# A change to a kernel

A Trainium2 kernel in raw Bass for eight cores. Each change is traced through the code before it is run; then its result is given, and at the end why.

## The inputs

From the reference program:

~~~python
kernel_name = 'mk_seq_postln_d1_jaxref_4096_a620c1'
def setup_inputs(seed: int = 0):
    np.random.seed(seed)
    _w = jnp.asarray
    def _L0_attn_setup():
        import jax, jax.numpy as jnp
        import numpy as np
        from jax import lax
        BLOCK_LEN = 128
        NEG_INF = -1000000000.0
        key = jax.random.key(seed)
        ks = jax.random.split(key, 8)
        N, L, Dm = (2, 8192, 4096)
        W, H, dh = (1024, 16, 64)
        s = lambda fan: 1.0 / np.sqrt(fan)
        return {'inputs': jax.random.normal(ks[0], (N, L, Dm), jnp.float32), 'conv_w': jax.random.normal(ks[1], (3, Dm, 3 * W), jnp.float32) * s(3 * Dm), 'conv_b': jnp.zeros((3 * W,), jnp.float32), 'wq': jax.random.normal(ks[2], (W, H, dh), jnp.float32) * s(W), 'bq': jnp.zeros((H, dh), jnp.float32), 'wk': jax.random.normal(ks[3], (W, H, dh), jnp.float32) * s(W), 'bk': jnp.zeros((H, dh), jnp.float32), 'wv': jax.random.normal(ks[4], (W, H, dh), jnp.float32) * s(W), 'bv': jnp.zeros((H, dh), jnp.float32), 'wo': jax.random.normal(ks[5], (H, dh, W), jnp.float32) * s(H * dh), 'bo': jnp.zeros((W,), jnp.float32), 'proj_w': jax.random.normal(ks[6], (W, Dm), jnp.float32) * s(W), 'proj_b': jnp.zeros((Dm,), jnp.float32)}
    _L0_attn_in = _L0_attn_setup()
    def _L0_ffn_setup():
        import jax, jax.numpy as jnp
        import numpy as np
        B, L, H, Dh, M = (4, 2048, 16, 256, 1024)
        D = H * Dh
        key = jax.random.key(seed)
        kx, ku, kd, kp = jax.random.split(key, 4)
        x = jax.random.normal(kx, (B, L, D), dtype=jnp.float32)
        up = jax.random.normal(ku, (H, Dh, M), dtype=jnp.float32)
        down = jax.random.normal(kd, (H, M, Dh), dtype=jnp.float32)
        perm = jax.random.permutation(kp, D)
        return {'x': x, 'up': up, 'down': down, 'perm': perm}
    _L0_ffn_in = _L0_ffn_setup()
    _d = {
        "L0_attn_inputs": _L0_attn_in["inputs"],
        "L0_attn_conv_w": _L0_attn_in["conv_w"],
        "L0_attn_conv_b": _L0_attn_in["conv_b"],
        "L0_attn_wq": _L0_attn_in["wq"],
        "L0_attn_bq": _L0_attn_in["bq"],
        "L0_attn_wk": _L0_attn_in["wk"],
        "L0_attn_bk": _L0_attn_in["bk"],
        "L0_attn_wv": _L0_attn_in["wv"],
        "L0_attn_bv": _L0_attn_in["bv"],
        "L0_attn_wo": _L0_attn_in["wo"],
        "L0_attn_bo": _L0_attn_in["bo"],
        "L0_attn_proj_w": _L0_attn_in["proj_w"],
        "L0_attn_proj_b": _L0_attn_in["proj_b"],
        "L0_ffn_up": _L0_ffn_in["up"],
        "L0_ffn_down": _L0_ffn_in["down"],
        "L0_ffn_perm": _L0_ffn_in["perm"],
    }
    _x0 = _d["L0_attn_inputs"]
    _d["L0_attn_inputs"] = jax.random.normal(jax.random.fold_in(jax.random.key(seed), 1), (1, 8192, 4096), dtype=_x0.dtype)
    del _x0
    return _d
~~~

## The kernel

This version passes the check below. Parts that the changes do not touch are left out, as marked.

~~~python
import numpy as np
import ml_dtypes
import concourse.bass as bass
import concourse.mybir as mybir
from contextlib import ExitStack
from concourse.bass_utils import run_bass_kernel_spmd
F32 = mybir.dt.float32
BF16 = mybir.dt.bfloat16
I32 = mybir.dt.int32
AF = mybir.ActivationFunctionType
ALU = mybir.AluOpType
AX = mybir.AxisListType
NCORE = 8
T = 1024
D = 4096
W = 1024
H = 16
CO = 3072
NB = 8
NG = 8
GROUPS = ([(c, g) for g in range(NG) for c in (0, 1)]
          + [(c, g) for c in range(2, 23) for g in range(NG)]
          + [(23, g) for g in (4, 5, 6, 7, 1, 2, 3, 0)])
LAST = {c: max(i for i, cg in enumerate(GROUPS) if cg[0] == c) for c in range(24)}
TAIL = len(GROUPS) - NG
EVAC0 = {LAST[c] + 2: c for c in range(23)}
EVAC1 = {LAST[c] + (3 if c else 2): c for c in range(23)}
SEMS = ['cset', 'ck', 'xst0', 'xst1', 'xst2', 'xst3', 'xst4',
        'wst0', 'wst1', 'wst2', 'wld',
        'dve_v', 'dve_t', 'dve_u', 'act_u', 'pe_u', 'act_a', 'dve_ev',
        'dve_const', 'dve_khz',
        'pe_qkv', 'act_qkv',
# ... lines 33 to 43 stand in the diff
    return fold(ap, shape)
def f32(t, o32, *shape):
    n = int(np.prod(shape))
    return fold(t[:, o32:o32 + n], shape)
def fold(ap, shape):
    if len(shape) == 1:
        return ap
    names = [f"d{i}" for i in range(len(shape))]
    return ap.rearrange("p (" + " ".join(names) + ") -> p " + " ".join(names),
                        **{n: s for n, s in zip(names, shape)})
class Mem:
    def __init__(self, nc, ent):
        self.nc = nc
        self.dram(nc)
        sb = lambda n, s, d: ent(nc.sbuf_tensor(n, s, d))
        self.c_ident = sb("c_ident", [128, 128], BF16)
        self.c_mask = sb("c_mask", [128, 128], BF16)
        self.c_perm = sb("c_perm", [128, 32], I32)
        self.c_convb = sb("c_convb", [128, 24], F32)
        self.c_bq = sb("c_bq", [128, 8], F32)
        self.c_bqs = sb("c_bqs", [128, 8], F32)
        self.c_bk = sb("c_bk", [128, 8], F32)
        self.c_bv = sb("c_bv", [128, 8], F32)
        self.c_bvb = sb("c_bvb", [128, 8], BF16)
# ... lines 68 to 83 stand in the diff
        self.wstage = f32(AR, 45056, 3, 3, 512)
        self.U = bf(AR, 49664, 2, 4, 4, 128)
        self.Uf = bf(AR, 49664, 2, 4, 512)
        self.tsum = f32(AR, 51712, 512)
        self.half = sb("half", [128, 512], F32)[:, :]
        self.qh = bf(AR1, 0, 8, 1024)
        self.khLz = f32(AR1, 4096, 4096)
        self.khHz = f32(AR1, 8192, 4096)
# ... lines 92 to 134 stand in the diff
    def dram(self, nc):
# ... lines 136 to 142 stand in the diff
        self.d_wk = ein("wk", [W, W], F32)
        self.d_wv = ein("wv", [W, W], F32)
        self.d_bq = ein("bq", [128, 8], F32)
        self.d_bk = ein("bk", [128, 8], F32)
# ... lines 147 to 171 stand in the diff
        return self.flat[:, pr * 1024:(pr + 1) * 1024]
QKV_SEQ = ([('q', m, tt) for m in range(8) for tt in range(2)]
           + [('k', m, tt) for m in range(8) for tt in range(2)]
           + [('v', b, mh) for b in range(NB) for mh in range(2)])
def tensor_prog(t, M, S):
    for i, (c, g) in enumerate(GROUPS):
        t.wait_ge(S['act_u'], i + 1)
        t.wait_ge(S['dve_u'], i + 1)
        if c < 2:
            t.wait_ge(S['dve_v'], 2 * g + 2)
        elif i == 0 or GROUPS[i - 1][0] != c:
            t.wait_ge(S['dve_ev'], 2 * (c - 1))
        for k in range(4):
            for j, u in enumerate((0, 2, 3, 1)):
                mm = t.matmul(M.bank((c % 2) * 4 + j), M.U[:, i % 2, u, k, :],
                              M.V[:, g * 4 + k, j, :],
                              start=(i % 8 == 0 and k == 0) if c > 1 else (g == 0 and k == 0),
                              stop=(i == LAST[c] and k == 3))
        mm.then_inc(S['pe_u'], 1)
    for i, (kind, a, b) in enumerate(QKV_SEQ):
        if i == 0:
            t.wait_ge(S['wld'], 16)
            t.wait_ge(S['dve_ev'], 46)
        if i == 16:
            t.wait_ge(S['wld'], 32)
        if i == 32:
            t.wait_ge(S['wld'], 48)
# ... lines 199 to 201 left out
        for k in range(8):
            if kind == 'q':
                l, r = M.wq[:, k, a * 128:(a + 1) * 128], M.qkv[:, k, b * 512:(b + 1) * 512]
            elif kind == 'k':
# ... lines 206 to 208 left out
            mm = t.matmul(M.bank(i % 2), l, r, start=(k == 0), stop=(k == 7))
        mm.then_inc(S['pe_qkv'], 1)
    for it in range(16):
# ... lines 212 to 224 left out
        for hl in range(8):
            mm = t.matmul(sc8[:, hl, :], M.c_ident[:, :], M.c_mask[:, :],
                          start=False, stop=(hl % 4 == 3))
        mm.then_inc(S['pe_sc'], 1)
# ... lines 229 to 231 left out
        for hl in range(8):
            mm = t.transpose(M.ptbank[pr][:, hl * 128:(hl + 1) * 128],
                             M.p[:, hl, :], M.c_ident[:, :])
        mm.then_inc(S['pe_tp'], 1)
# ... lines 236 to 239 left out
        for hl in range(8):
            h = hg * 8 + hl
            off = (h % 2) * 64
            mm = t.matmul(ob[off:off + 64, hl // 2, :],
                          M.vh[:, b, h * 64:(h + 1) * 64], M.pT4[:, pr, hl, :],
                          start=True, stop=True,
                          tile_position=(0, 64) if h % 2 else None)
        mm.then_inc(S['pe_o'], 1)
    t.wait_ge(S['act_o'], 16)
    t.wait_ge(S['wld'], 64)
    for mo in range(8):
        for kc in range(8):
            mm = t.matmul(M.PS[:, 1, mo:mo + 1], M.wo[:, kc, mo * 128:(mo + 1) * 128],
                          M.c_bvb[:, kc:kc + 1], start=(kc == 0), stop=(kc == 7))
    mm.then_inc(S['pe_bvwo'], 1)
    for i in range(16):
        m, tt = i // 2, i % 2
        if i == 0:
            t.wait_ge(S['dve_bvwo'], 1)
        if i >= 2:
            t.wait_ge(S['act_wo'], i - 1)
        for c in range(8):
            mm = t.matmul(M.bank(i % 2), M.wo[:, c, m * 128:(m + 1) * 128],
# ... lines 263 to 359 stand in the diff
    v.tensor_copy(M.c_bvb[:, :], M.c_bv[:, :]).then_inc(S['dve_const'], 1)
    xst = [S[f'xst{n}'] for n in range(5)]
    wst = [S[f'wst{n}'] for n in range(3)]
    def inputs(xg):
        v.wait_ge(xst[xg % 5], 16 * (xg // 5 + 1))
        e, o = M.xstage5[:, xg % 5, :, 0, :], M.xstage5[:, xg % 5, :, 1, :]
        e0, e1, o0, o1 = e[:, :, 0:512], e[:, :, 1:513], o[:, :, 0:512], o[:, :, 1:513]
        out = M.V[:, 2 * xg:2 * xg + 2, :, :]
        v.tensor_sub(out[:, :, 0, :], e0, e1)
        v.tensor_add(out[:, :, 1, :], o0, e1)
        v.tensor_sub(out[:, :, 2, :], e1, o0)
        v.tensor_sub(out[:, :, 3, :], o1, o0).then_inc(S['dve_v'], 1)
    nt = 0
    gathered = M.qkv.rearrange("p c (b r n) -> p c b r n", b=8, r=2)
    def half_out(c, sign, r, last_u):
        nonlocal nt
        ps = [M.bank((c % 2) * 4 + j) for j in range(4)]
        v.wait_ge(S['act_a'], c + 1)
        v.wait_ge(S['dve_u'], last_u)
        v.wait_ge(S['dve_ev'], 2 * c + r)
        v.scalar_tensor_tensor(M.tsum, ps[2], sign, M.half,
                               ALU.mult, ALU.add).then_inc(S['dve_t'], 1)
# ... lines 382 to 387 left out
    for i, (c, g) in enumerate(GROUPS):
# ... lines 389 to 394 left out
        if i:
            v.wait_ge(S['dve_u'], i)
# ... lines 397 to 405 left out
        v.tensor_sub(M.Uf[:, i % 2, 3, :], M.tsum, w[:, 2, :]).then_inc(S['dve_u'], 1)
# ... lines 407 to 412 left out
    v.wait_ge(S['pe_u'], TAIL + 6)
    v.memset(M.khHz[0:64, :], 0).then_inc(S['dve_khz'], 1)
    half_out(23, 0.5, 0, len(GROUPS))
    half_out(23, -0.5, 1, len(GROUPS))
    for it in range(16):
        pr = it % 2
        v.wait_ge(S['pe_sc'], it + 1)
        v.reduce_max(M.nmx[:, pr:pr + 1], M.scores(pr), axis=AX.X,
                     negate=True).then_inc(S['dve_red'], 1)
        v.wait_ge(S['act_exp'], it + 1)
        v.reduce_sum(M.ssum8, M.p, axis=AX.X).then_inc(S['dve_soft'], 1)
        v.wait_ge(S['dve_soft'], 2 * it + 1)
        v.reciprocal(M.rec8, M.ssum8).then_inc(S['dve_soft'], 1)
        v.wait_ge(S['dve_soft'], 2 * it + 2)
        for hl in range(8):
            op = v.tensor_scalar(M.p[:, hl, :], M.p[:, hl, :],
                                 M.rec8[:, hl:hl + 1], None, ALU.mult)
        op.then_inc(S['dve_p'], 1)
        v.wait_ge(S['pe_tp'], it + 1)
        if it >= 2:
            v.wait_ge(S['pe_o'], it - 1)
        v.tensor_copy(M.pT2[:, pr, :], M.ptbank[pr]).then_inc(S['dve_pt'], 1)
# ... lines 435 to 508 stand in the diff
        s.wait_ge(S['pe_u'], LAST[c] + 1)
        if c >= 1:
            s.wait_ge(S['dve_ev'], 2 * c)
        s.activation(M.half, M.bank((c % 2) * 4 + 1), AF.Identity,
                     bias=M.c_convb[:, c:c + 1], scale=0.5).then_inc(S['act_a'], 1)
    for i, (c, g) in enumerate(GROUPS):
        s.wait_ge(wst[i % 3], 16 * (i // 3 + 1))
        if i >= 2:
            s.wait_ge(S['pe_u'], i - 1)
        if i == 0:
            s.wait_ge(S['ck'], 144)
        s.activation(M.Uf[:, i % 2, 0:2, :], M.wstage[:, i % 3, 0:2, :],
                     AF.Identity).then_inc(S['act_u'], 1)
        if i in EVAC0:
            half(EVAC0[i])
    half(23)
    s.wait_ge(S['dve_const'], 2)
    for i, (kind, a, b) in enumerate(QKV_SEQ):
        bk, cols = M.bank(i % 2), slice(b * 512, (b + 1) * 512)
        s.wait_ge(S['pe_qkv'], i + 1)
        if kind == 'q':
            op = s.activation(M.qh[:, a, cols], bk, AF.Identity,
                              bias=M.c_bqs[:, a:a + 1], scale=0.125)
        elif kind == 'k':
            s.activation(M.khL[0:64, a, cols], bk[0:64, :], AF.Identity,
                         bias=M.c_bk[0:64, a:a + 1])
            op = s.activation(M.khH[64:128, a, cols], bk[64:128, :], AF.Identity,
                              bias=M.c_bk[64:128, a:a + 1])
        else:
            op = s.activation(M.vh[:, a, cols], bk, AF.Identity)
        op.then_inc(S['act_qkv'], 1)
    pf = M.p.rearrange("p a b -> p (a b)")
    for it in range(16):
        b, hg, pr = it // 2, it % 2, it % 2
        s.wait_ge(S['dve_red'], it + 1)
        if it >= 1:
            s.wait_ge(S['pe_tp'], it)
        s.activation(pf, M.scores(pr), AF.Exp,
                     bias=M.nmx[:, pr:pr + 1]).then_inc(S['act_exp'], 1)
        s.wait_ge(S['pe_o'], it + 1)
        s.activation(M.o[:, hg * 4:(hg + 1) * 4, b * 128:(b + 1) * 128],
                     M.obank(pr), AF.Identity).then_inc(S['act_o'], 1)
    s.wait_ge(S['dve_bvwo'], 1)
    for i in range(16):
        m, tt = i // 2, i % 2
# ... lines 554 to 600 stand in the diff
                     (M.c_bk, M.d_bk), (M.c_bv, M.d_bv), (M.c_bo, M.d_bo),
                     (M.c_projb, M.d_pb)]:
        g.dma_start(dst[:, :], src[:, :]).then_inc(S['ck'], 16)
    wmat = lambda d: d.ap().rearrange("(c p) m -> p c m", p=128)
    for n, (dst, src) in enumerate([(M.wq, M.d_wq), (M.wk, M.d_wk), (M.wv, M.d_wv)]):
        g.wait_ge(S['pe_u'], TAIL + 1 + n)
        if n:
            g.wait_ge(S['wld'], 16 * n)
        g.dma_start(dst, wmat(src)).then_inc(S['wld'], 16)
# ... lines 610 to 663 stand in the diff
    def inputs(xg):
        if xg >= 5:
            y.wait_ge(S['dve_v'], xg - 4)
        y.dma_start(M.xstage5[:, xg % 5, :, :, :], M.xeo[xg, :, :, :, :]).then_inc(xst[xg % 5], 16)
    for i, (c, g) in enumerate(GROUPS):
        if c < 2:
            inputs(2 * g + c)
        if i >= 3:
# ... lines 672 to 689 stand in the diff
    M = Mem(nc, es.enter_context)
    S = {n: es.enter_context(nc.semaphore(n)) for n in SEMS}
    with nc.Block() as block:
        @block.tensor
        def _(t):
            tensor_prog(t, M, S)
        @block.vector
        def _(v):
            vector_prog(v, M, S)
        @block.scalar
        def _(s):
            scalar_prog(s, M, S)
        @block.gpsimd
        def _(g):
            gpsimd_prog(g, M, S)
        @block.sync
        def _(y):
            sync_prog(y, M, S)
    return nc
def kernel(**inputs):
    x = np.ascontiguousarray(
        np.asarray(inputs["L0_attn_inputs"], np.float32).reshape(8192, D))
    gpad = np.zeros((8320, D), np.float32)
    gpad[1:8193] = x
    tok = np.arange(T).reshape(NB, 64, 2).transpose(0, 2, 1).reshape(-1)
    order = tok[:128]
    causal = order[:, None] >= order[None, :]
    mask = np.where(causal, np.float32(0.0), np.float32(-1e9))
    ident = np.eye(128, dtype=ml_dtypes.bfloat16)
    def get(n, *shape):
        return np.asarray(inputs["L0_" + n], np.float32).reshape(*shape)
    def cols(n, c):
        return np.ascontiguousarray(get(n, c, 128).T)
    common = {
        "conv_w": np.ascontiguousarray(
            get("attn_conv_w", 3, NG, 4, 128, 24, 128)[[0, 2, 1]]
            .transpose(4, 1, 3, 0, 2, 5)).reshape(24, NG, 128, 3, 512),
        "conv_b": cols("attn_conv_b", 24),
        "wq": np.ascontiguousarray(get("attn_wq", W, W)),
        "wk": np.ascontiguousarray(get("attn_wk", W, W)),
        "wv": np.ascontiguousarray(get("attn_wv", W, W)),
        "bq": cols("attn_bq", 8),
        "bk": cols("attn_bk", 8),
# ... lines 733 to 742 stand in the diff
    }
    in_maps = []
    for c in range(NCORE):
# ... lines 746 to 757 stand in the diff
~~~

## The check

Each version is built for the chip and then run in the instruction-level simulator with its race detector on. The run must end, and the outputs must be finite and agree with the reference within bounds. A version can fail by a data race, a semaphore race, a deadlock, NaN or inf, wrong values, a read of memory that it has not written, or a refusal by the build. The simulator fills memory that was never written with NaN and refuses most reads of bytes that still belong to an earlier tile.

## Change 1, to the kernel above

~~~diff
--- before.py
+++ after.py
@@ -33,11 +33,25 @@
         'pe_sc', 'dve_red', 'act_exp', 'dve_soft', 'dve_p', 'pe_tp', 'dve_pt',
         'pe_o', 'act_o',
         'pe_bvwo', 'dve_bvwo', 'pe_wo', 'act_wo',
-        'xs0', 'xs1', 'pe_pj', 'dve_s1', 'act_sq', 'pe_st', 'yst0', 'yst1',
-        'dve_ln', 'act_sd', 'pe_bc',
-        'gat0', 'gat1', 'upl0', 'upl1', 'dnl0', 'dnl1', 'sct0', 'sct1',
-        'dve_n', 'dve_yp', 'pe_up', 'act_g', 'pe_dn', 'dve_s2', 'dve_c2',
-        'pe_st2', 's2l0', 's2l1', 'dve_fs', 'dve_fin', 'out0', 'out1']
+        'pw0', 'pw1', 'pw2', 'pw3', 'xs0', 'xs1', 'xs2', 'yst0', 'yst1', 'yst2',
+        'pe_pj', 'dve_s1', 'act_sq', 'pe_st',
+        'act_fq', 'pe_fm', 'pe_fe', 'dve_f', 'act_sd',
+        'dve_n', 'dve_yp', 'pe_up', 'act_g', 'pe_dn', 'dve_s2', 'act_c', 'pe_s2',
+        'dve_lo', 'dve_lt']
+SEMS += [f'wl{n}' for n in range(9)] + [f'gat{n}' for n in range(8)]
+SEMS += [f'sct{n}' for n in range(8)]
+TASKS = [(h, 0) for h in range(H)] + [(h, 1) for h in range(H - 1, -1, -1)]
+NT = len(TASKS)
+NR = 24
+NW = 9
+WSLOT = (4, 5, 8, 0, 1, 2, 3, 6, 7)
+RELOAD = H - NW
+def wslot(t):
+    h, hf = TASKS[t]
+    if hf and h < RELOAD:
+        owner = H - 1 - (RELOAD - 1 - h)
+        return WSLOT[owner % NW], (3 if owner >= NW else 2)
+    return WSLOT[h % NW], (2 if h >= NW else 1)
 def bf(t, o32, *shape):
     n = int(np.prod(shape))
     ap = t[:, o32:o32 + n // 2].bitcast(BF16)
@@ -68,16 +82,15 @@
         self.c_bvwo = sb("c_bvwo", [128, 8], F32)
         self.c_bo = sb("c_bo", [128, 8], F32)
         self.c_projb = sb("c_projb", [128, 32], F32)
-        self.c_onesb = sb("c_onesb", [128, 1], BF16)
-        self.c_onesr = sb("c_onesr", [1, 128], F32)
-        self.c_eps = sb("c_eps", [1, 1], F32)
+        self.c_ones = sb("c_ones", [128, 64], BF16)
+        self.c_onesf = sb("c_onesf", [128, 128], F32)
+        self.c_eps = sb("c_eps", [128, 1], F32)
         AR = sb("AR", [128, 52256], F32)
         AR1 = AR[:, 0:16384]
         AR2 = AR[:, 16384:32768]
         AR3 = AR[:, 32768:45056]
         SC = AR[:, 45056:49152]
         SC2 = AR[:, 49152:50720]
-        SR = AR[:, 50720:52256]
         self.PS = ent(nc.psum_tensor("PS", [128, 8, 512], F32))
         self.V = bf(AR, 0, 32, 4, 512)
         self.xstage5 = f32(AR, 32768, 5, 2, 2, 513)
@@ -92,43 +105,33 @@
         self.khL = bf(AR1, 4096, 8, 1024)
         self.khH = bf(AR1, 8192, 8, 1024)
         self.vh = bf(AR1, 12288, 8, 1024)
-        self.s1 = f32(AR1, 0, 32, 512)
-        self.yp = f32(AR1, 0, 2, 2, 1024)
-        self.ypbf = bf(AR1, 4096, 2, 2, 1024)
-        self.hid = bf(AR1, 6144, 8, 1024)
-        self.s2h = f32(AR1, 10240, 2, 2, 1024)
-        self.sfin = f32(AR1, 0, 2, 2048)
-        self.ofin = f32(AR1, 4096, 2, 2048)
-        self.s2bf = bf(AR2, 0, 2, 2048)
-        self.sq2bf = bf(AR2, 4096, 2, 2048)
+        self.R = f32(AR, 0, NR, 2, 512)
+        self.Wring = bf(AR, 24576, NW, 4096)
+        self.Wup = bf(AR, 24576, NW, 2, 2, 1024)[:, :, 0, :, :]
+        self.Wdn = bf(AR, 24576, NW, 2, 8, 256)[:, :, 1, :, :]
+        self.yp = bf(AR, 43008, 4, 2, 512)
+        self.hid = bf(AR, 45056, 2, 8, 512)
+        self.mean = f32(AR, 49152, 2, 512)
+        self.rstd = f32(AR, 50176, 2, 512)
+        self.sstat = bf(AR, 51200, 2, 2, 512)
+        self.xstage = f32(AR, 45056, 3, 2, 512)
+        self.s1 = f32(AR, 10240, 3, 2, 512)
+        self.s1bf = bf(AR, 13312, 2, 2, 512)
+        self.sqbf = bf(AR, 14336, 2, 2, 512)
         self.wq = bf(AR2, 0, 8, 1024)
         self.wk = bf(AR2, 4096, 8, 1024)
         self.wv = bf(AR2, 8192, 8, 1024)
-        self.pw = bf(AR2, 0, 8, 4096)
+        self.pw = bf(AR2, 0, 4, 8, 1024)
         self.qkv = bf(AR3, 0, 24, 1024)
         self.o = bf(AR3, 0, 8, 1024)
         self.ao = bf(AR3, 4096, 8, 1024)
         self.wo = bf(AR3, 8192, 8, 1024)
-        self.xstage = f32(AR3, 0, 2, 4, 512)
-        self.m_rep = f32(AR3, 8192, 1024)
-        self.A_rep = f32(AR3, 9216, 1024)
-        self.m2bc = f32(AR3, 8192, 2, 512)
-        self.A2bc = f32(AR3, 9216, 2, 512)
-        self.m2rep = f32(AR3, 0, 2048)
-        self.A2rep = f32(AR3, 2048, 2048)
-        self.s1bf = bf(SC, 2048, 2, 512)
-        self.sqbf = bf(SC, 2560, 2, 512)
-        self.up_bf = bf(SC, 0, 2, 2, 1024)
-        self.dn_bf = bf(SC, 2048, 2, 8, 256)
         self.p = bf(SC2, 0, 8, 128)
         self.pT4 = bf(SC2, 512, 2, 8, 128)
         self.pT2 = bf(SC2, 512, 2, 1024)
         self.nmx = f32(SC2, 1536, 8)
         self.ssum8 = f32(SC2, 1544, 8)
         self.rec8 = f32(SC2, 1552, 8)
-        self.slotA = SR[0:1, 0:512]
-        self.slotB = SR[0:1, 512:1024]
-        self.slotC = SR[0:1, 1024:1536]
         self.flat = self.PS[:, :, :].rearrange("p b n -> p (b n)")
         self.ptbank = [self.PS[:, 4, :].bitcast(BF16),
                        self.PS[:, 7, :].bitcast(BF16)]
@@ -136,7 +139,7 @@
         def ein(n, s, d):
             return nc.dram_tensor(n, s, d, kind="ExternalInput")
         self.xeo = ein("xeo", [16, 128, 2, 2, 513], F32)
-        self.xT = ein("xT", [D, T], F32)
+        self.xT = ein("xT", [2, 16, 128, 2, 512], F32)
         self.conv_w = ein("conv_w", [24, NG, 128, 3, 512], F32)
         self.conv_b = ein("conv_b", [128, 24], F32)
         self.d_wq = ein("wq", [W, W], F32)
@@ -147,25 +150,19 @@
         self.d_bv = ein("bv", [128, 8], F32)
         self.d_wo = ein("wo", [W, W], F32)
         self.d_bo = ein("bo", [128, 8], F32)
-        self.d_pw = ein("proj_w", [W, D], F32)
+        self.d_pw = ein("proj_w", [4, 128, 8, 1024], F32)
         self.d_pb = ein("proj_b", [128, 32], F32)
-        self.d_up = ein("up", [H, 256, 1024], F32)
-        self.d_dn = ein("down", [H, 1024, 256], F32)
+        self.d_ffn = ein("ffn", [H, 128, 4096], F32)
         self.d_perm = ein("perm", [128, 32], I32)
         self.d_mask = ein("mask", [128, 128], BF16)
         self.d_ident = ein("ident", [128, 128], BF16)
-        self.out_fm = nc.dram_tensor("out_fm", [D, T], F32, kind="ExternalOutput")
-        self.y_sc = nc.dram_tensor("y_sc", [D, T], F32, kind="Internal")
-        self.s2_sc = nc.dram_tensor("s2_sc", [D, T], F32, kind="Internal")
-        rows = lambda t: t.ap().rearrange("(c p) n -> p c n", p=128)
-        self.xT_r = rows(self.xT)
-        self.y_r = rows(self.y_sc)
-        self.s2_r = rows(self.s2_sc)
-        self.out_r = rows(self.out_fm)
+        self.out = [nc.dram_tensor(f"out{n}", [D, 512], F32, kind="ExternalOutput")
+                    for n in range(2)]
+        self.y = [nc.dram_tensor(f"y{n}", [D, 512], F32, kind="Internal")
+                  for n in range(2)]
+        self.y_r = [t.ap().rearrange("(c p) n -> p c n", p=128) for t in self.y]
     def bank(self, b):
         return self.PS[:, b, :]
-    def row(self, b):
-        return self.PS[0:1, b, :]
     def obank(self, pr):
         return self.PS[:, 6 if pr else 5, :].rearrange("p (j n) -> p j n", j=4)
     def scores(self, pr):
@@ -263,97 +260,104 @@
                           M.o[:, c, tt * 512:(tt + 1) * 512],
                           start=(c == 0), stop=(c == 7))
         mm.then_inc(S['pe_wo'], 1)
-    t.wait_ge(S['wld'], 80)
+    def fin_mean(k, bank):
+        t.wait_ge(S['act_fq'], k + 1)
+        t.matmul(M.bank(bank), M.c_onesf[0:64, :], M.half[0:64, :],
+                 start=True, stop=True).then_inc(S['pe_fm'], 1)
+    def fin_sq(k, bank):
+        if bank == 7:
+            t.wait_ge(S['dve_f'], 4 * k + 1)
+        t.matmul(M.bank(bank), M.c_onesf[64:128, :], M.half[64:128, :],
+                 start=True, stop=True).then_inc(S['pe_fe'], 1)
+    def colsums(s, q, first, last):
+        for j in range(2):
+            t.matmul(M.PS[0:64, 6, :], M.c_ones[:, :], s[:, j, :],
+                     start=(first and j == 0), stop=(last and j == 1))
+        for j in range(2):
+            mm = t.matmul(M.PS[64:128, 6, :], M.c_ones[:, :], q[:, j, :],
+                          start=(first and j == 0), stop=(last and j == 1),
+                          tile_position=(0, 64))
+        return mm
+    def stats(p):
+        t.wait_ge(S['act_sq'], p + 1)
+        if p == 16:
+            t.wait_ge(S['act_fq'], 1)
+        colsums(M.s1bf[:, p % 2, :, :], M.sqbf[:, p % 2, :, :],
+                p % 16 == 0, p % 16 == 15).then_inc(S['pe_st'], 1)
     t.wait_ge(S['act_wo'], 16)
     t.wait_ge(S['cset'], 3)
-    for tt in range(2):
-        def stats(pn):
-            t.wait_ge(S['act_sq'], tt * 32 + pn + 1)
-            t.matmul(M.row(2), M.c_onesb[:, :], M.s1bf[:, pn % 2, :],
-                     start=(pn == 0), stop=(pn == 31))
-            t.matmul(M.row(3), M.c_onesb[:, :], M.sqbf[:, pn % 2, :],
-                     start=(pn == 0), stop=(pn == 31)).then_inc(S['pe_st'], 1)
-        for n in range(32):
-            fn = tt * 32 + n
-            if fn >= 2:
-                t.wait_ge(S['dve_s1'], fn - 1)
-            for k in range(8):
-                mm = t.matmul(M.bank(fn % 2), M.pw[:, k, n * 128:(n + 1) * 128],
-                              M.ao[:, k, tt * 512:(tt + 1) * 512],
-                              start=(k == 0), stop=(k == 7))
-            mm.then_inc(S['pe_pj'], 1)
-            if n >= 2:
-                stats(n - 2)
-        stats(30)
-        stats(31)
-        t.wait_ge(S['dve_ln'], 8 * tt + 6)
-        t.matmul(M.bank(4), M.c_onesr[:, :], M.slotA, start=True, stop=True)
-        t.matmul(M.bank(5), M.c_onesr[:, :], M.slotB, start=True,
-                 stop=True).then_inc(S['pe_bc'], 1)
-    upl, dnl = [S['upl0'], S['upl1']], [S['dnl0'], S['dnl1']]
-    def stats2(hs, m):
-        q, ch, tt = m // 4, (m // 2) % 2, m % 2
-        if m == 0:
-            t.wait_ge(S['dve_c2'], hs + 1)
-        src = M.s2bf if q == 0 else M.sq2bf
-        mm = t.matmul(M.row(4 + 2 * q + tt), M.c_onesb[:, :],
-                      src[:, hs % 2, ch * 1024 + tt * 512:ch * 1024 + (tt + 1) * 512],
-                      start=(hs == 0 and ch == 0), stop=(hs == H - 1 and ch == 1))
-        if m == 7:
-            mm.then_inc(S['pe_st2'], 1)
-    for h in range(H):
-        for m in range(8):
-            mf = h * 8 + m
-            if m == 0:
-                t.wait_ge(upl[h % 2], 16 * (h // 2 + 1))
-                t.wait_ge(S['dve_yp'], h + 1)
-                if h >= 1:
-                    t.wait_ge(S['dve_s2'], 2 * h)
-            if mf >= 2:
-                t.wait_ge(S['act_g'], mf - 1)
-            for tt in range(2):
+    for i in range(64):
+        hf, n = i // 32, i % 32
+        if hf == 0 and n % 8 == 0:
+            t.wait_ge(S[f'pw{n // 8}'], 16)
+        if i >= 4:
+            t.wait_ge(S['dve_s1'], i - 3)
+        for k in range(8):
+            mm = t.matmul(M.bank(i % 4), M.pw[:, n // 8, k, (n % 8) * 128:(n % 8 + 1) * 128],
+                          M.ao[:, k, hf * 512:(hf + 1) * 512],
+                          start=(k == 0), stop=(k == 7))
+        mm.then_inc(S['pe_pj'], 1)
+        if i % 2 and i >= 5:
+            stats((i - 5) // 2)
+        if i == 39:
+            fin_mean(0, 4)
+            fin_sq(0, 5)
+    def up(n):
+        slot, load = wslot(n)
+        t.wait_ge(S[f'wl{slot}'], 16 * load)
+        t.wait_ge(S['dve_yp'], n + 1)
+        if n == 0:
+            t.wait_ge(S['dve_s1'], 64)
+        for mp in range(4):
+            turn = 4 * n + mp
+            if turn >= 2:
+                t.wait_ge(S['act_g'], turn - 1)
+            for m in range(2):
+                col = (2 * mp + m) * 128
                 for kc in range(2):
-                    mm = t.matmul(M.bank((m % 2) * 2 + tt),
-                                  M.up_bf[:, h % 2, kc, m * 128:(m + 1) * 128],
-                                  M.ypbf[:, h % 2, kc, tt * 512:(tt + 1) * 512],
+                    mm = t.matmul(M.bank(2 * (turn % 2) + m),
+                                  M.Wup[:, slot, kc, col:col + 128], M.yp[:, n % 4, kc, :],
                                   start=(kc == 0), stop=(kc == 1))
             mm.then_inc(S['pe_up'], 1)
-            if h >= 1:
-                stats2(h - 1, m)
-        t.wait_ge(S['act_g'], h * 8 + 8)
-        t.wait_ge(dnl[h % 2], 16 * (h // 2 + 1))
+    def down(n):
+        slot, _ = wslot(n)
+        t.wait_ge(S['act_g'], 4 * n + 4)
+        if n == 0:
+            t.wait_ge(S['dve_f'], 3)
+        else:
+            t.wait_ge(S['dve_s2'], n)
         for dh in range(2):
-            for tt in range(2):
-                for mc in range(8):
-                    mm = t.matmul(M.bank(dh * 2 + tt),
-                                  M.dn_bf[:, h % 2, mc, dh * 128:(dh + 1) * 128],
-                                  M.hid[:, mc, tt * 512:(tt + 1) * 512],
-                                  start=(mc == 0), stop=(mc == 7))
-            mm.then_inc(S['pe_dn'], 1)
-    for m in range(8):
-        stats2(H - 1, m)
-    t.wait_ge(S['dve_s2'], 2 * H)
-    for tt in range(2):
-        t.wait_ge(S['dve_ln'], 16 + 8 * tt + 6)
-        t.matmul(M.bank(tt * 2), M.c_onesr[:, :], M.slotA, start=True, stop=True)
-        t.matmul(M.bank(tt * 2 + 1), M.c_onesr[:, :], M.slotB, start=True,
-                 stop=True).then_inc(S['pe_bc'], 1)
-def row_stats(v, M, S, k, row_s, row_q, dst_m, dst_a, bc_m, bc_a):
-    ln, n0 = S['dve_ln'], 8 * k
-    v.tensor_copy(M.slotA, row_s).then_inc(ln, 1)
-    v.tensor_copy(M.slotB, row_q).then_inc(ln, 1)
-    v.wait_ge(ln, n0 + 1)
-    v.tensor_scalar_mul(M.slotA, M.slotA, 1.0 / D).then_inc(ln, 1)
-    v.wait_ge(ln, n0 + 3)
-    v.tensor_mul(M.slotC, M.slotA, M.slotA).then_inc(ln, 1)
-    v.wait_ge(ln, n0 + 4)
-    v.scalar_tensor_tensor(M.slotB, M.slotB, 1.0 / D, M.slotC,
-                           ALU.mult, ALU.subtract).then_inc(ln, 1)
-    v.wait_ge(S['act_sd'], k + 1)
-    v.reciprocal(M.slotB, M.slotC).then_inc(ln, 1)
-    v.wait_ge(S['pe_bc'], k + 1)
-    v.tensor_copy(dst_m, bc_m).then_inc(ln, 1)
-    v.tensor_copy(dst_a, bc_a).then_inc(ln, 1)
+            for mc in range(8):
+                mm = t.matmul(M.bank(4 + dh), M.Wdn[:, slot, mc, dh * 128:(dh + 1) * 128],
+                              M.hid[:, n % 2, mc, :], start=(mc == 0), stop=(mc == 7))
+        mm.then_inc(S['pe_dn'], 1)
+    def stats2(n):
+        t.wait_ge(S['act_c'], n + 1)
+        if n % 16 == 0:
+            t.wait_ge(S['act_fq'], 2 + n // 16)
+        colsums(M.sstat[:, 0, :, :], M.sstat[:, 1, :, :],
+                n % 16 == 0, n % 16 == 15).then_inc(S['pe_s2'], 1)
+    up(0)
+    stats(30)
+    stats(31)
+    for n in range(NT):
+        if n + 1 < NT:
+            up(n + 1)
+        if n == 1:
+            fin_sq(1, 7)
+        if n == 17:
+            fin_mean(2, 7)
+        down(n)
+        if n == 0:
+            fin_mean(1, 7)
+        if n == 17:
+            fin_sq(2, 7)
+        if n >= 1:
+            stats2(n - 1)
+    stats2(NT - 1)
+    t.wait_ge(S['act_g'], 4 * NT)
+    fin_mean(3, 0)
+    fin_sq(3, 1)
 def vector_prog(v, M, S):
     v.wait_ge(S['ck'], 144)
     v.tensor_scalar_mul(M.c_bqs[:, :], M.c_bq[:, :], 0.125).then_inc(S['dve_const'], 1)
@@ -435,74 +439,83 @@
     v.wait_ge(S['pe_bvwo'], 1)
     v.scalar_tensor_tensor(M.c_bvwo[:, :], M.PS[:, 1, 0:8], 1.0, M.c_bo[:, :],
                            ALU.mult, ALU.add).then_inc(S['dve_bvwo'], 1)
-    xs = [S['xs0'], S['xs1']]
-    for tt in range(2):
-        if tt == 1:
-            v.wait_ge(S['yst0'], 16 * 8)
-            v.wait_ge(S['yst1'], 16 * 8)
-        for n in range(32):
-            fn, gi = tt * 32 + n, tt * 8 + n // 4
-            v.wait_ge(S['pe_pj'], fn + 1)
-            v.wait_ge(xs[gi % 2], 16 * (gi // 2 + 1))
-            v.scalar_tensor_tensor(M.s1[:, n, :], M.bank(fn % 2),
-                                   M.c_projb[:, n:n + 1],
-                                   M.xstage[:, (n // 4) % 2, n % 4, :],
-                                   ALU.add, ALU.add).then_inc(S['dve_s1'], 1)
-        v.wait_ge(S['pe_st'], 32 * (tt + 1))
-        row_stats(v, M, S, tt, M.row(2), M.row(3),
-                  M.m_rep[:, tt * 512:(tt + 1) * 512],
-                  M.A_rep[:, tt * 512:(tt + 1) * 512], M.bank(4), M.bank(5))
-    gat, sct = [S['gat0'], S['gat1']], [S['sct0'], S['sct1']]
-    def norm(h):
-        n0 = 4 * h
-        v.wait_ge(gat[h % 2], 32 * (h // 2 + 1))
-        if h == 0:
-            v.wait_ge(S['dve_ln'], 16)
-        if h >= 2:
-            v.wait_ge(S['pe_up'], 8 * (h - 1))
-        for j in range(2):
-            y = M.yp[:, h % 2, j, :]
-            v.tensor_sub(y, y, M.m_rep).then_inc(S['dve_n'], 1)
-            v.wait_ge(S['dve_n'], n0 + 2 * j + 1)
-            v.tensor_mul(y, y, M.A_rep).then_inc(S['dve_n'], 1)
-        v.wait_ge(S['dve_n'], n0 + 4)
-        v.tensor_copy(M.ypbf[:, h % 2, :, :], M.yp[:, h % 2, :, :]).then_inc(S['dve_yp'], 1)
-    norm(0)
-    for h in range(H):
-        if h + 1 < H:
-            norm(h + 1)
-        for dh in range(2):
-            v.wait_ge(S['pe_dn'], 2 * h + dh + 1)
-            if dh == 0 and h >= 2:
-                v.wait_ge(sct[h % 2], 32 * (h // 2))
-            v.tensor_add(M.s2h[:, h % 2, dh, :], M.flat[:, dh * 1024:(dh + 1) * 1024],
-                         M.yp[:, h % 2, dh, :]).then_inc(S['dve_s2'], 1)
-        if h >= 2:
-            v.wait_ge(S['pe_st2'], h - 1)
-        v.wait_ge(S['dve_s2'], 2 * h + 2)
-        sf = M.s2h[:, h % 2, :, :].rearrange("p a b -> p (a b)")
-        v.tensor_copy(M.s2bf[:, h % 2, :], sf)
-        v.tensor_mul(M.sq2bf[:, h % 2, :], sf, sf).then_inc(S['dve_c2'], 1)
-    for tt in range(2):
-        if tt == 0:
-            v.wait_ge(S['pe_st2'], H)
-        row_stats(v, M, S, 2 + tt, M.row(4 + tt), M.row(6 + tt),
-                  M.m2bc[:, tt, :], M.A2bc[:, tt, :],
-                  M.bank(tt * 2), M.bank(tt * 2 + 1))
-    v.wait_ge(S['dve_ln'], 32)
-    m2, A2 = M.m2bc.rearrange("p a b -> p (a b)"), M.A2bc.rearrange("p a b -> p (a b)")
-    for j in range(2):
-        v.tensor_copy(M.m2rep[:, j * 1024:(j + 1) * 1024], m2).then_inc(S['dve_fs'], 1)
-        v.tensor_copy(M.A2rep[:, j * 1024:(j + 1) * 1024], A2).then_inc(S['dve_fs'], 1)
-    v.wait_ge(S['dve_fs'], 4)
-    s2l, outs = [S['s2l0'], S['s2l1']], [S['out0'], S['out1']]
-    for q in range(16):
-        v.wait_ge(s2l[q % 2], 16 * (q // 2 + 1))
-        if q >= 2:
-            v.wait_ge(outs[q % 2], 16 * (q // 2))
-        v.tensor_sub(M.ofin[:, q % 2, :], M.sfin[:, q % 2, :], M.m2rep).then_inc(S['dve_fs'], 1)
-        v.wait_ge(S['dve_fs'], 5 + q)
-        v.tensor_mul(M.ofin[:, q % 2, :], M.ofin[:, q % 2, :], M.A2rep).then_inc(S['dve_fin'], 1)
+    two = lambda ap: ap.unsqueeze(1).broadcast_to([128, 2, 512])
+    def fin(k, bank_m, bank_e):
+        mean, rstd = M.mean[:, k % 2, :], M.rstd[:, k % 2, :]
+        v.wait_ge(S['pe_fm'], k + 1)
+        v.tensor_copy(mean, M.bank(bank_m)).then_inc(S['dve_f'], 1)
+        v.wait_ge(S['dve_f'], 4 * k + 1)
+        v.tensor_mul(rstd, mean, mean).then_inc(S['dve_f'], 1)
+        v.wait_ge(S['pe_fe'], k + 1)
+        v.wait_ge(S['dve_f'], 4 * k + 2)
+        v.tensor_sub(rstd, M.bank(bank_e), rstd).then_inc(S['dve_f'], 1)
+    def fin_rstd(k):
+        rstd = M.rstd[:, k % 2, :]
+        v.wait_ge(S['act_sd'], k + 1)
+        v.reciprocal(rstd, rstd).then_inc(S['dve_f'], 1)
+    def norm(n):
+        hf = n // 16
+        r = M.R[:, n % NR, :, :]
+        v.wait_ge(S[f'gat{n % 8}'], 32 * (n // 8 + 1))
+        v.wait_ge(S['dve_f'], 4 * hf + 4)
+        v.tensor_sub(r, r, two(M.mean[:, hf, :])).then_inc(S['dve_n'], 1)
+        v.wait_ge(S['dve_n'], 2 * n + 1)
+        v.tensor_mul(r, r, two(M.rstd[:, hf, :])).then_inc(S['dve_n'], 1)
+        if n >= 4:
+            v.wait_ge(S['pe_up'], 4 * (n - 3))
+        v.wait_ge(S['dve_n'], 2 * n + 2)
+        v.tensor_copy(M.yp[:, n % 4, :, :], r).then_inc(S['dve_yp'], 1)
+    def add(n):
+        r = M.R[:, n % NR, :, :]
+        v.wait_ge(S['pe_dn'], n + 1)
+        v.wait_ge(S['dve_yp'], n + 1)
+        v.tensor_add(r, M.PS[:, 4:6, :], r).then_inc(S['dve_s2'], 1)
+    def lnout(u):
+        hf = u // 16
+        r = M.R[:, u % NR, :, :]
+        v.wait_ge(S['act_c'], u + 1)
+        v.wait_ge(S['dve_s2'], u + 1)
+        v.wait_ge(S['dve_f'], 4 * (2 + hf) + 4)
+        v.tensor_sub(r, r, two(M.mean[:, hf, :])).then_inc(S['dve_lt'], 1)
+        v.wait_ge(S['dve_lt'], u + 1)
+        v.tensor_mul(r, r, two(M.rstd[:, hf, :])).then_inc(S['dve_lo'], 1)
+    for i in range(64):
+        p, j = i // 2, i % 2
+        v.wait_ge(S['pe_pj'], i + 1)
+        v.wait_ge(S[f'xs{p % 3}'], 16 * (p // 3 + 1))
+        if j == 0 and p >= 3:
+            v.wait_ge(S[f'yst{p % 3}'], 16 * (p // 3))
+            v.wait_ge(S['act_sq'], p - 2)
+        v.scalar_tensor_tensor(M.s1[:, p % 3, j, :], M.bank(i % 4),
+                               M.c_projb[:, i % 32:i % 32 + 1], M.xstage[:, p % 3, j, :],
+                               ALU.add, ALU.add).then_inc(S['dve_s1'], 1)
+        if i == 42:
+            fin(0, 4, 5)
+        if i == 46:
+            fin_rstd(0)
+        if i in (50, 54, 58):
+            norm((i - 50) // 4)
+    for n in range(NT):
+        if n == 17:
+            fin(2, 7, 7)
+        add(n)
+        if n == 0:
+            fin(1, 7, 7)
+        if n == 3:
+            fin_rstd(1)
+        if n == 18:
+            fin_rstd(2)
+        if n + 3 < NT:
+            norm(n + 3)
+        if n >= 19:
+            lnout(n - 19)
+    lnout(13)
+    lnout(14)
+    lnout(15)
+    fin(3, 0, 1)
+    fin_rstd(3)
+    for u in range(16, NT):
+        lnout(u)
 def scalar_prog(s, M, S):
     wst = [S[f'wst{n}'] for n in range(3)]
     def half(c):
@@ -554,47 +567,60 @@
         s.wait_ge(S['pe_wo'], i + 1)
         s.activation(M.ao[:, m, tt * 512:(tt + 1) * 512], M.bank(i % 2),
                      AF.Identity, bias=M.c_bvwo[:, m:m + 1]).then_inc(S['act_wo'], 1)
-    xs = [S['xs0'], S['xs1']]
-    def xload(tt, grp):
-        gi = tt * 8 + grp
-        if gi == 0:
-            s.wait_ge(S['pe_wo'], 16)
-        if gi >= 2:
-            s.wait_ge(S['dve_s1'], 4 * (gi - 2) + 4)
-        s.dma_start(M.xstage[:, grp % 2, :, :],
-                    M.xT_r[:, grp * 4:(grp + 1) * 4,
-                           tt * 512:(tt + 1) * 512]).then_inc(xs[gi % 2], 16)
-    for tt in range(2):
-        xload(tt, 0)
-        xload(tt, 1)
-        for n in range(32):
-            fn = tt * 32 + n
-            s.wait_ge(S['dve_s1'], fn + 1)
+    def fin_copy(k):
+        if k < 2:
+            s.wait_ge(S['pe_st'], 16 * (k + 1))
+        else:
+            s.wait_ge(S['pe_s2'], 16 * (k - 1))
+        if k >= 1:
+            s.wait_ge(S['pe_fe'], k)
+        s.activation(M.half, M.bank(6), AF.Identity,
+                     scale=1.0 / (64 * D)).then_inc(S['act_fq'], 1)
+    def fin_sqrt(k):
+        rstd = M.rstd[:, k % 2, :]
+        s.wait_ge(S['dve_f'], 4 * k + 3)
+        s.activation(rstd, rstd, AF.Sqrt, bias=M.c_eps[:, :]).then_inc(S['act_sd'], 1)
+    for p in range(32):
+        s.wait_ge(S['dve_s1'], 2 * p + 2)
+        if p >= 2:
+            s.wait_ge(S['pe_st'], p - 1)
+        s.activation(M.s1bf[:, p % 2, :, :], M.s1[:, p % 3, :, :], AF.Identity)
+        s.activation(M.sqbf[:, p % 2, :, :], M.s1[:, p % 3, :, :],
+                     AF.Square).then_inc(S['act_sq'], 1)
+        if p == 16:
+            fin_copy(0)
+        if p == 21:
+            fin_sqrt(0)
+    def gelu(n):
+        for mp in range(4):
+            s.wait_ge(S['pe_up'], 4 * n + mp + 1)
             if n >= 2:
-                s.wait_ge(S['pe_st'], tt * 32 + n - 1)
-            s.activation(M.s1bf[:, n % 2, :], M.s1[:, n, :], AF.Identity)
-            s.activation(M.sqbf[:, n % 2, :], M.s1[:, n, :],
-                         AF.Square).then_inc(S['act_sq'], 1)
-            if n % 4 == 3 and n // 4 + 2 < 8:
-                xload(tt, n // 4 + 2)
-        s.wait_ge(S['dve_ln'], 8 * tt + 5)
-        s.activation(M.slotC, M.slotB, AF.Sqrt, bias=M.c_eps[:, :]).then_inc(S['act_sd'], 1)
-    for h in range(H):
-        for m in range(8):
-            s.wait_ge(S['pe_up'], h * 8 + m + 1)
-            s.activation(M.hid[:, m, :],
-                         M.flat[:, (m % 2) * 1024:(m % 2 + 1) * 1024],
+                s.wait_ge(S['pe_dn'], n - 1)
+            s.activation(M.hid[:, n % 2, 2 * mp:2 * mp + 2, :],
+                         M.PS[:, 2 * (mp % 2):2 * (mp % 2) + 2, :],
                          AF.Gelu).then_inc(S['act_g'], 1)
-    for tt in range(2):
-        s.wait_ge(S['dve_ln'], 16 + 8 * tt + 5)
-        s.activation(M.slotC, M.slotB, AF.Sqrt, bias=M.c_eps[:, :]).then_inc(S['act_sd'], 1)
-    for q in range(1, 16, 2):
-        s.wait_ge(S['dve_fin'], q + 1)
-        s.dma_start(M.out_r[:, 2 * q:2 * q + 2, :],
-                    M.ofin[:, 1, :].rearrange("p (c n) -> p c n", c=2)).then_inc(S['out1'], 16)
+    gelu(0)
+    fin_copy(1)
+    for n in range(NT):
+        if n == 17:
+            fin_copy(2)
+        if n + 1 < NT:
+            gelu(n + 1)
+        if n == 2:
+            fin_sqrt(1)
+        if n == 18:
+            fin_sqrt(2)
+        s.wait_ge(S['dve_s2'], n + 1)
+        if n >= 1:
+            s.wait_ge(S['pe_s2'], n)
+        s.activation(M.sstat[:, 0, :, :], M.R[:, n % NR, :, :], AF.Identity)
+        s.activation(M.sstat[:, 1, :, :], M.R[:, n % NR, :, :],
+                     AF.Square).then_inc(S['act_c'], 1)
+    fin_copy(3)
+    fin_sqrt(3)
 def gpsimd_prog(g, M, S):
-    g.memset(M.c_onesb[:, :], 1.0).then_inc(S['cset'], 1)
-    g.memset(M.c_onesr[:, :], 1.0).then_inc(S['cset'], 1)
+    g.memset(M.c_ones[:, :], 1.0).then_inc(S['cset'], 1)
+    g.memset(M.c_onesf[:, :], 1.0).then_inc(S['cset'], 1)
     g.memset(M.c_eps[:, :], 1e-5).then_inc(S['cset'], 1)
     for dst, src in [(M.c_ident, M.d_ident), (M.c_mask, M.d_mask),
                      (M.c_perm, M.d_perm), (M.c_convb, M.conv_b), (M.c_bq, M.d_bq),
@@ -610,54 +636,65 @@
     g.wait_ge(S['pe_qkv'], 48)
     g.wait_ge(S['wld'], 48)
     g.dma_start(M.wo, wmat(M.d_wo)).then_inc(S['wld'], 16)
-    g.wait_ge(S['wld'], 64)
-    g.dma_start(M.pw.rearrange("p c (u n) -> p c u n", u=2),
-                M.d_pw.ap().rearrange("(c p) (u n) -> p c u n", p=128,
-                                      u=2)).then_inc(S['wld'], 16)
-    gat, upl = [S['gat0'], S['gat1']], [S['upl0'], S['upl1']]
-    dnl, sct = [S['dnl0'], S['dnl1']], [S['sct0'], S['sct1']]
-    g.wait_ge(S['yst0'], 16 * 16)
-    g.wait_ge(S['yst1'], 16 * 16)
-    g.wait_ge(S['pe_st'], 64)
-    def loads(h):
-        if h >= 2:
-            g.wait_ge(S['dve_s2'], 2 * (h - 1))
+    for n in range(4):
+        g.dma_start(M.pw[:, n, :, :], M.d_pw[n, :, :, :]).then_inc(S[f'pw{n}'], 16)
+    def weights(n):
+        slot, _ = wslot(n)
+        g.dma_start(M.Wring[:, slot, :], M.d_ffn[TASKS[n][0], :, :]).then_inc(S[f'wl{slot}'], 16)
+    def gather(n):
+        h, hf = TASKS[n]
+        if n >= 8:
+            g.wait_ge(S['dve_yp'], n - 7)
+        if n >= NR:
+            g.wait_ge(S[f'sct{(n - NR) % 8}'], 32 * ((n - NR) // 8 + 1))
         for j in range(2):
             g.indirect_dma_start(
-                M.yp[:, h % 2, j, :], None, M.y_sc[:, :],
+                M.R[:, n % NR, j, :], None, M.y[hf][:, :],
                 bass.IndirectOffsetOnAxis(ap=M.c_perm[:, 2 * h + j:2 * h + j + 1], axis=0)
-            ).then_inc(gat[h % 2], 16)
-        if h >= 2:
-            g.wait_ge(S['pe_up'], 8 * (h - 1))
-        g.dma_start(M.up_bf[:, h % 2, :, :],
-                    M.d_up.ap()[h].rearrange("(c p) m -> p c m", p=128)).then_inc(upl[h % 2], 16)
-        if h >= 2:
-            g.wait_ge(S['pe_dn'], 2 * (h - 1))
-        g.dma_start(M.dn_bf[:, h % 2, :, :],
-                    M.d_dn.ap()[h].rearrange("(c p) m -> p c m", p=128)).then_inc(dnl[h % 2], 16)
-    def scatter(h):
-        g.wait_ge(S['dve_s2'], 2 * h + 2)
+            ).then_inc(S[f'gat{n % 8}'], 16)
+    def scatter(u):
+        h, hf = TASKS[u]
+        g.wait_ge(S['dve_lo'], u + 1)
+        if u >= 8:
+            g.wait_ge(S[f'sct{u % 8}'], 32 * (u // 8))
         for j in range(2):
             g.indirect_dma_start(
-                M.s2_sc[:, :],
+                M.out[hf][:, :],
                 bass.IndirectOffsetOnAxis(ap=M.c_perm[:, 2 * h + j:2 * h + j + 1], axis=0),
-                M.s2h[:, h % 2, j, :], None).then_inc(sct[h % 2], 16)
-    loads(0)
-    loads(1)
-    for h in range(H):
-        if h >= 1:
-            scatter(h - 1)
-        if h + 2 < H:
-            loads(h + 2)
-    scatter(H - 1)
-    s2l = [S['s2l0'], S['s2l1']]
-    g.wait_ge(sct[0], 32 * 8)
-    g.wait_ge(sct[1], 32 * 8)
-    for q in range(16):
-        if q >= 2:
-            g.wait_ge(S['dve_fin'], q - 1)
-        g.dma_start(M.sfin[:, q % 2, :].rearrange("p (c n) -> p c n", c=2),
-                    M.s2_r[:, 2 * q:2 * q + 2, :]).then_inc(s2l[q % 2], 16)
+                M.R[:, u % NR, j, :], None).then_inc(S[f'sct{u % 8}'], 16)
+    g.wait_ge(S['pe_wo'], 16)
+    weights(0)
+    weights(1)
+    weights(2)
+    for n in range(3):
+        g.wait_ge(S[f'yst{n}'], 16 * (6 if n == 0 else 5))
+    for n in range(8):
+        gather(n)
+    g.wait_ge(S['pe_pj'], 56)
+    weights(3)
+    weights(4)
+    g.wait_ge(S['pe_pj'], 64)
+    for n in range(5, 9):
+        weights(n)
+    for n in range(3):
+        g.wait_ge(S[f'yst{n}'], 16 * (11 if n < 2 else 10))
+    g.wait_ge(S['pe_st'], 32)
+    for n in range(NT):
+        g.wait_ge(S['pe_dn'], n + 1)
+        if n + NW < H:
+            weights(n + NW)
+        if n >= 16 and n - 16 < RELOAD:
+            weights(n + NW)
+        if n + 8 < NT and n < 16:
+            gather(n + 8)
+        if n >= 19:
+            scatter(n - 19)
+        if 20 <= n and n + 4 < NT:
+            gather(n + 4)
+    for u in range(13, NT):
+        scatter(u)
+    for n in range(8):
+        g.wait_ge(S[f'sct{n}'], 32 * 4)
 def sync_prog(y, M, S):
     xst = [S[f'xst{n}'] for n in range(5)]
     wst = [S[f'wst{n}'] for n in range(3)]
@@ -672,18 +709,22 @@
             y.wait_ge(S['act_u'], i - 2)
             y.wait_ge(S['dve_u'], i - 2)
         y.dma_start(M.wstage[:, i % 3, :, :], M.conv_w[c, g, :, :, :]).then_inc(wst[i % 3], 16)
-    yst = [S['yst0'], S['yst1']]
-    for tt in range(2):
-        for n in range(1, 32, 2):
-            y.wait_ge(S['dve_s1'], tt * 32 + n + 1)
-            y.dma_start(M.y_r[:, n - 1:n + 1, tt * 512:(tt + 1) * 512],
-                        M.s1[:, n - 1:n + 1, :]).then_inc(yst[(n // 2) % 2], 16)
-    for q in range(0, 16, 2):
-        y.wait_ge(S['dve_fin'], q + 1)
-        y.dma_start(M.out_r[:, 2 * q:2 * q + 2, :],
-                    M.ofin[:, 0, :].rearrange("p (c n) -> p c n", c=2)).then_inc(S['out0'], 16)
-    y.wait_ge(S['out0'], 16 * 8)
-    y.wait_ge(S['out1'], 16 * 8)
+    def residual(p):
+        if p >= 3:
+            y.wait_ge(S['dve_s1'], 2 * (p - 2))
+        y.dma_start(M.xstage[:, p % 3, :, :],
+                    M.xT[p // 16, p % 16, :, :, :]).then_inc(S[f'xs{p % 3}'], 16)
+    y.wait_ge(S['act_u'], len(GROUPS))
+    y.wait_ge(S['dve_u'], len(GROUPS))
+    for p in range(3):
+        residual(p)
+    for p in range(32):
+        if p + 3 < 32:
+            residual(p + 3)
+        y.wait_ge(S['dve_s1'], 2 * p + 2)
+        c = 2 * (p % 16)
+        y.dma_start(M.y_r[p // 16][:, c:c + 2, :],
+                    M.s1[:, p % 3, :, :]).then_inc(S[f'yst{p % 3}'], 16)
 def build_nc():
     nc = bass.Bass("TRN2", target_bir_lowering=False)
     es = ExitStack()
@@ -733,10 +774,13 @@
         "bv": cols("attn_bv", 8),
         "wo": np.ascontiguousarray(get("attn_wo", W, W)),
         "bo": cols("attn_bo", 8),
-        "proj_w": np.ascontiguousarray(get("attn_proj_w", W, D)),
+        "proj_w": np.ascontiguousarray(
+            get("attn_proj_w", 8, 128, 4, 1024).transpose(2, 1, 0, 3)),
         "proj_b": cols("attn_proj_b", 32),
-        "up": np.ascontiguousarray(get("ffn_up", H, 256, 1024)),
-        "down": np.ascontiguousarray(get("ffn_down", H, 1024, 256)),
+        "ffn": np.ascontiguousarray(np.concatenate(
+            [get("ffn_up", H, 2, 128, 1024).transpose(0, 2, 1, 3).reshape(H, 128, 2048),
+             get("ffn_down", H, 8, 128, 256).transpose(0, 2, 1, 3).reshape(H, 128, 2048)],
+            axis=2)),
         "perm": np.ascontiguousarray(np.asarray(inputs["L0_ffn_perm"], np.int32).reshape(32, 128).T),
         "mask": mask.astype(ml_dtypes.bfloat16),
         "ident": ident,
@@ -746,12 +790,13 @@
         m = dict(common)
         xc = gpad[c * T:c * T + 1026].reshape(513, 2, 16, 2, 128)
         m["xeo"] = np.ascontiguousarray(xc.transpose(2, 4, 3, 1, 0))
-        m["xT"] = np.ascontiguousarray(x[c * T + tok].T)
+        xt = x[c * T + tok].reshape(2, 512, 16, 2, 128)
+        m["xT"] = np.ascontiguousarray(xt.transpose(0, 2, 4, 3, 1))
         in_maps.append(m)
     nc = build_nc()
     res = run_bass_kernel_spmd(nc, in_maps, core_ids=list(range(NCORE)))
-    parts = [res.results[c]["out_fm"] for c in range(NCORE)]
     full = np.empty((8192, D), np.float32)
     for c in range(NCORE):
-        full[c * T + tok] = parts[c].T
+        for n in range(2):
+            full[c * T + tok[n * 512:(n + 1) * 512]] = res.results[c][f"out{n}"].T
     return full.reshape(1, 8192, D)
~~~

### Trace

1. Hunks in order.
 - SEMS and helpers: new `pw*`, `xs2`, `yst2`, `wl0..8`, `gat0..7`, `sct0..7`, `TASKS` (32), `wslot`.
 - Mem: `c_ones`, `c_onesf`, `c_eps` resized; the late-phase AR views are redrawn.
 - dram: `xT`, `proj_w`, `ffn` are repacked; `out0/1` and `y0/1` replace full-width tensors.
 - Tensor: projection over banks 0-3, sums in bank 6, final matmuls in 4, 5, 7, 0, 1; `up`/`down` per half.
 - Vector: `fin`, `norm`, `add`, `lnout`. Scalar: `fin_copy`, `fin_sqrt`, `gelu`, sums.
 - Gpsimd: weight ring, gather, scatter. Sync: residual loads and y stores. Host: repacking and reassembly.

2. AR map, in f32 words. `R` 0..24576; `Wring` 24576..43008 (2048 a slot); `yp` 43008..45056; `hid` 45056..49152; `mean` to 50176; `rstd` to 51200; `sstat` to 52224, below 52256. Shared with earlier phases: `s1` 10240..13312, `s1bf` to 14336, `sqbf` to 15360 (R slots 10-14); `pw` 16384..32768 (R slots 16-23, ring 0-3); `o` (ring 4, 5); `ao` (ring 6, 7); `wo` (ring 8 and `yp`); `xstage` 45056..48128 (under `hid`).

3. Space. AR 209024 + half 2048 + ident/mask 512 + perm 128 + convb 96 + four 32s + bvb 16 + bvwo/bo 64 + projb 128 = 212144. New constants: 128 + 512 + 4, giving 212788. The usable space is about 208 KiB, and rounding each tensor to 32 bytes gives 212832. It fits, narrowly.

4. Ring loads. `weights(0..2)` take slots 4, 5, 8 after `pe_wo` 16, when `o` and `wo` are finished. Slots 0 and 1 are words 24576..28672, which is `pw[2]`; its last read is i=55, and the line waits `pe_pj` 56. Slots 2, 3, 6, 7 wait 64. In the loop n=0..6 loads task n+9 into `WSLOT[n]` after `pe_dn` n+1, load 2. At n=16 (head 15, slot `WSLOT[6]`) task 25 is loaded, head 6; `wslot` gives owner 9+6=15, same slot, load 3. At n=22 task 31, head 0, owner 9, `WSLOT[0]`. Heads 7 and 8 keep load 1. Every count agrees.

5. Could `pw` land on live weights? It is issued after `pe_qkv` 48 and `wld` 48, so wq, wk and wv have been read. The dropped `wld` 64 wait protected no shared memory: `wo` sits in AR3. `wld` still reaches 64 for the tensor wait.

6. Residuals and y. `residual(0..2)` starts after all `act_u` and `dve_u`, so wstage has been read. Pair p reuses its stage after `dve_s1` 2(p-2). Vector overwrites `s1[p%3]` after `yst` 16*(p//3) and `act_sq` p-2, so pair p-3 is stored, copied and squared. Pair 18's store therefore cannot begin before yst0 reaches 96: one DMA is in flight per semaphore. The Trainium skill warns that two DMAs sharing one semaphore can meet a threshold early; that does not arise here. Counts for half 0 are 6, 5, 5, and overall 11, 11, 10, as the gather waits say.

7. Gather slots. 0-7 cover qh and khL, dead after `pe_wo`. Slots 8 onward are gathered after all `yst`, `pe_st` 32 and `pe_dn`, so s1, s1bf and sqbf are free. `gather(24)` at n=20 waits `sct0` 32; `scatter(0)` was issued at n=19 after `dve_lo` 1. Each pair of indirect DMAs adds 32 and every wait is for a whole 32.

8. Does the projection deadlock? `stats(15)` is at i=35 and `stats(16)` at i=37, needing `act_fq` 1. Scalar p=16 first raises `act_sq` to 17, then waits `pe_st` 16, met by i=35. Tensor i=39 runs the final pair into banks 4 and 5; vector reads them at i=42; scalar's sqrt at p=21 follows `dve_f` 3; `fin_rstd(0)` at i=46 follows. `norm(0)` at i=50 needs gather 0, which depends only on pairs 0-15.

9. Start of the FFN. `up(0)` waits `dve_s1` 64, which frees banks 0-3. Its turn 2 needs `act_g` 1; scalar leaves its pair loop at p=31 needing `pe_st` 30, which i=63 supplied. `stats(30)` and `stats(31)` follow, then `fin_copy(1)`. `down(0)` waits `dve_f` 3 for banks 4 and 5. Vector n=0 holds inside `fin(1)` for `pe_fe` 2; the tensor reaches `fin_sq(1,7)` after `up(2)`, which needs only `dve_yp` 3 (done at i=58) and gelu(2), which needs `add(0)`, placed before `fin(1)`. It closes.

10. Is n=17 a cycle? Scalar's `fin_copy(2)` needs `pe_s2` 16, issued at tensor n=16. `up(18)` needs `gelu(18)` after that copy; `fin_mean(2,7)`, then `down(17)` needing `dve_s2` 17. Vector sits in `fin(2)` before `add(17)`, so `dve_s2` is 17 already. `fin_sq(2,7)` waits `dve_f` 9, the mean copy. `stats2(16)` needs `act_c` 17 and `act_fq` 3, both earlier. No loop.

11. End. `lnout(13..15)`, then `fin(3,0,1)`: the tensor waits `act_g` 128, so banks 0 and 1 are read out. `dve_f` reaches 16, and `lnout(16..31)` waits 16. `mean[1]` is overwritten after `norm(31)`, run at n=28. Final `sct` waits are 128 each, four scatters of 32.

12. Bank 6. Sums write partitions 0-63 and squares 64-127, separate quadrants. The Trainium skill has `start` clear only the bank's written quadrants, so the two groups do not erase each other. Each restart follows the copy through `act_fq`. Each of the 64 rows holds the column sum; scaled by 1/(64D) and summed over 64 rows, it gives the mean and E[x²].

13. `fin_sq` reads `c_onesf[64:128]` and `half[64:128]` with no `tile_position`. The Trainium skill says the row position must match where the operands start, and partition 64 is a legal start. Whether the builder derives it is not on the page; the doubt stays but shows no illegal position. Both operands are fp32 with matching partitions.

14. Same-engine hazards. `add` waits `dve_yp`, `lnout` waits `dve_s2` and `act_c`, each multiply waits its subtract, `yp[n%4]` waits `pe_up` 4(n-3). Scalar's `sstat` waits `pe_s2` n; `hid[n%2]` waits `pe_dn` n-1. The `add` takes one PSUM input.

15. Host. xT is (half, pair, partition, j, 512), feature (2p+j)*128+partition, matching `y_r` and `c_projb`. proj_w gives [block, p, k, col]. ffn joins up [p, kc, 1024] and down [p, mc, 256], matching `Wup` and `Wdn`; gpsimd issues the casts. Output columns return through `tok` halves.

16. No fault is established. The riskiest new access is the gather over the old s1 area, closed by the full `yst` waits and `g.wait_ge(S['pe_st'], 32)`. The remaining doubts are the build's treatment of the partition-64 matmul and the tight space. The forecast is a pass.

Verdict before the run: it passes the check (chance of passing: 80 in 100).

### Result

The version passed the check. It also gave the right result on a Trainium2 chip.

## Why change 1 passed

A near version deadlocked:

~~~text
DeadlockException: Deadlock detected!
simulate(): machine quiescent with 5 timeline(s) still parked — deadlock:
  Core 0: DVE waits for PE, PE waits for DVE.
  Core 0: DVE is stuck at I-9438 (EventSemaphore, just before kernel.py:472): pe_dn (Sem158) is 1 and must be >= 2. PE I-5618 (Matmult, kernel.py:331) would add 1, but comes 19 instructions after I-5599, where PE is stuck; 30 more instructions would add to it.
  Core 0: PE is stuck at I-5599 (EventSemaphore, just before kernel.py:270): dve_f (Sem152) is 4 and must be >= 5. DVE I-9442 (TensorCopy, kernel.py:446) would add 1, but comes 4 instructions after I-9438, where DVE is stuck; 11 more instructions would add to it.
[cut]
~~~

From that version to this one:

~~~diff
--- before.py
+++ after.py
@@ -497,11 +497,11 @@
             norm((i - 50) // 4)
     for n in range(NT):
+        if n == 17:
+            fin(2, 7, 7)
         add(n)
-        if n == 1:
+        if n == 0:
             fin(1, 7, 7)
         if n == 3:
             fin_rstd(1)
-        if n == 17:
-            fin(2, 7, 7)
         if n == 18:
             fin_rstd(2)
~~~

The likeliest break was the order of `fin(1, 7, 7)` and `add(1)` on the vector engine. In its trip n=1 the tensor program runs `up(2)`, then `fin_sq(1,7)`, then `down(1)`. `fin_sq` begins with `t.wait_ge(S['dve_f'], 4 * k + 1)`, which is 5 for k=1. Four counts come from `fin(0, 4, 5)` and `fin_rstd(0)`; the fifth is the mean copy that opens `fin(1, 7, 7)`. `add(1)` waits for `pe_dn` 2, which `down(1)` supplies after `fin_sq`.

In the passing version, `if n == 0:` places `fin(1, 7, 7)` after `add(0)` and before `add(1)`. The copy waits only for `pe_fm` 2, and `fin_mean(1,7)` stands after `down(0)`, so `dve_f` reaches 5.

The near version ran it at n=1, after `add(1)`. Its message is exactly that pair: DVE at `pe_dn` 1 needing 2, PE at `dve_f` 4 needing 5, with the TensorCopy behind the stuck wait. The rule comes from the code and the message: each engine's waits block its later instructions.

The other move, `fin(2, 7, 7)`, did not cause this stop. There `down(17)` stands before `fin_sq(2,7)`, so the printed order closes either way; that alone was not run.

The trace in hindsight. Step 9 decided it: it follows vector and tensor through `fin(1)`, with `add(0)` before it, though it leaves unsaid that `fin_sq` waits for `dve_f` 5. Step 10 does the same for n=17.

One false step: step 9, "needs only `dve_yp` 3 (done at i=58) and gelu(2)". `up(2)` also waits for `wl8` 16, from `weights(2)`, issued after `pe_wo` 16; the conclusion stands.

The other numbers recount correctly, among them 212788 bytes, the load counts of 1, 2 and 3, and the 128 of the final `sct` waits.

The result settles both open doubts: the build accepts the matmul on partitions 64 to 127 and the tight space, and the chip gave the right result.

To carry over. When a consumer shares one PSUM bank in two steps between engines, write each engine's order around it and check that the copy freeing the bank comes before any wait on work that the other engine issues after its second write.
